# A change to a kernel

A Trainium2 kernel in Tile for eight cores. Each change is traced through the code before it is run; then its result is given, and at the end why.

## The inputs

From the reference program:

~~~python
kernel_name = 'mk_adaln_d2_jaxref_r8_a22627'
~~~

The reference program's inputs, by name, type and shape, before any split over the cores:

~~~text
L0_attn_x: bfloat16 [1, 2048, 128]
L0_attn_time_decay: bfloat16 [128, 1]
L0_attn_time_first: bfloat16 [128, 1]
L0_attn_time_mix: bfloat16 [1, 1, 128]
L0_attn_Wk: bfloat16 [128, 128]
L0_attn_Wv: bfloat16 [128, 128]
L0_attn_Wr: bfloat16 [128, 128]
L0_attn_Wo: bfloat16 [128, 128]
L0_ffn_Wg: bfloat16 [128, 8]
L0_ffn_bg: bfloat16 [8]
L0_ffn_W1: bfloat16 [8, 128, 512]
L0_ffn_b1: bfloat16 [8, 512]
L0_ffn_W2: bfloat16 [8, 512, 128]
L0_ffn_b2: bfloat16 [8, 128]
L0_ffn_Ws1: bfloat16 [1, 128, 512]
L0_ffn_bs1: bfloat16 [1, 512]
L0_ffn_Ws2: bfloat16 [1, 512, 128]
L0_ffn_bs2: bfloat16 [1, 128]
L0_c: bfloat16 [1, 128]
L0_wmod: bfloat16 [128, 768]
L1_attn_Wq: bfloat16 [128, 128]
L1_attn_bq: bfloat16 [128]
L1_attn_Wk: bfloat16 [128, 128]
L1_attn_bk: bfloat16 [128]
L1_attn_Wv: bfloat16 [128, 128]
L1_attn_bv: bfloat16 [128]
L1_ffn_router_w: bfloat16 [8, 128]
L1_ffn_wg: bfloat16 [8, 128, 512]
L1_ffn_wu: bfloat16 [8, 128, 512]
L1_ffn_wd: bfloat16 [8, 512, 128]
L1_c: bfloat16 [1, 128]
L1_wmod: bfloat16 [128, 768]
~~~

## The kernel

This version passes the check below. Parts that the changes do not touch are left out, as marked.

~~~python
import math
from contextlib import ExitStack
import ml_dtypes
import numpy as np
import concourse.bass as bass
from concourse import mybir
BF = mybir.dt.bfloat16
F32 = mybir.dt.float32
U32 = mybir.dt.uint32
I32 = mybir.dt.int32
A = mybir.AluOpType
AF = mybir.ActivationFunctionType
AX = mybir.AxisListType
ALL = [list(range(8))]
E60 = float(np.float32(math.exp(60.0)))
RANKS = {'l0_ups': -0.28, 'mod1': -1.26, 'prep': -0.01, ('bias', 0): -0.27, ('bias', 1): -0.06, ('tail', 0): -0.26, ('tail', 1): -0.44, ('proj', 0): -0.21, ('proj', 1): 0.23, ('tokens', 0): -0.08, ('tokens', 1): 0.37, ('bounds', 0): -0.16, ('bounds', 1): -0.34, ('shift', 0): -0.03, ('shift', 1): -0.41, ('check', 0): 0.03, ('check', 1): 0.0, ('moe', 0): -0.17, ('moe', 1): -0.21, ('combine', 0): -0.14, ('combine', 1): -0.25, ('ranks', 0, 0): 0.07, ('ranks', 0, 1): -0.19, ('ranks', 1, 0): -0.04, ('ranks', 1, 1): -0.05, 'gates1': 0.21, 'attend': -0.16, 'ups': 0.0}
class Loom:
    LAT = 0.2
    def __init__(self, **pools):
        self.free, self.events, self.chains = {}, {}, []
        self.pools = {k: [0.0] * n for k, n in pools.items()}
    def add(self, gen, rank=0.0, at=0.0):
        item = [at, rank, gen, None]
        if self.advance(item):
            self.chains.append(item)
    def sooner(self, a, ca, b, cb):
        return max(self.now, self.free.get(a, 0.0)) + ca <= max(self.now, self.free.get(b, 0.0)) + cb
    def advance(self, item):
        while True:
            self.now = item[0]
            h = next(item[2], None)
            if h is None:
                return False
            if h[0] == "set":
                self.events[h[1]] = item[0]
            elif h[0] == "delay":
                item[0] += h[1]
            elif h[0] == "put":
                self.pools[h[1]] = sorted(self.pools[h[1]] + [item[0]] * h[2])
            elif h[0] == "spawn":
                self.add(h[1], item[1], item[0])
            else:
                item[3] = h
                return True
    def run(self):
        while self.chains:
            best = None
            for it in self.chains:
                at, rank, _, h = it
                if h[0] == "wait":
                    if h[1] not in self.events:
                        continue
                    key = -1e9
                elif h[0] == "get":
                    if len(self.pools[h[1]]) < h[2]:
                        continue
                    key = max(at, self.pools[h[1]][h[2] - 1]) + rank
                else:
                    f = self.free.get(h[0], 0.0)
                    key = max(at, f) + rank - 0.1 * max(0.0, f - at)
                if best is None or key < best[0]:
# ... lines 62 to 65 left out
            if h[0] == "wait":
                it[0] = max(it[0], self.events[h[1]])
            elif h[0] == "get":
                it[0] = max(it[0], self.pools[h[1]][h[2] - 1])
                del self.pools[h[1]][: h[2]]
            else:
                t = max(it[0], self.free.get(h[0], 0.0)) + h[1]
                self.free[h[0]] = t
                it[0] = t + self.LAT
            if not self.advance(it):
                self.chains.remove(it)
def input_shard_spec():
    s = ("core_a", "core_b", "hbm")
    return {
        "L1_attn_Wq": (s, None),
        "L1_attn_bq": (s,),
        "L1_attn_Wk": (s, None),
        "L1_attn_bk": (s,),
        "L1_attn_Wv": (s, None),
        "L1_attn_bv": (s,),
    }
def kernel(tc, ins, outs):
    nc = tc.nc
    out = outs[0]
    V, S, G, T, SP = nc.vector, nc.scalar, nc.gpsimd, nc.tensor, nc.sync
    table = np.zeros((8, 128, 66), np.float32)
    for r in range(8):
        table[r, :, 0] = 1.0 if r > 0 else 0.0
        table[r, :, 1] = 1e-5
        for i in range(2):
# ... lines 96 to 113 left out
    def t_(shape, dt, name):
        return sb.tile(shape, dt, name=name)
    def big(shape, dt=F32):
        return ps.tile(shape, dt, name="big", bufs=2)
    def sm(shape, dt=F32):
        return ps.tile(shape, dt, name="sm", bufs=4)
    pid = SP.partition_id()
    X = t_([128, 3, 128], BF, "X")
# ... lines 122 to 126 left out
    V.memset(ones[:], 1.0)
    ident = t_([128, 128], BF, "ident")
    xd = ins["L0_attn_x"]
    WA = t_([128, 4, 128], BF, "WA")
# ... lines 131 to 137 left out
    S.dma_start(out=wmod[:, 0, :], in_=ins["L0_wmod"][:, :])
    S.dma_start(out=cols[:, 0:1], in_=ins["L0_c"][0, :].rearrange("(p o) -> p o", o=1))
    S.dma_start(out=cols[:, 1:2], in_=ins["L1_c"][0, :].rearrange("(p o) -> p o", o=1))
    G.dma_start(out=cols[:, 4:5], in_=ins["L0_attn_time_mix"][0, 0, :].rearrange("(p o) -> p o", o=1))
    G.dma_start(out=cols[:, 2:3], in_=ins["L0_attn_time_decay"][:, :])
    S.dma_start(out=WA[:, 0, :], in_=ins["L0_attn_Wk"][:, :])
    S.preload_act_table_set("natural_log_exp_and_others")
    G.dma_start(out=WA[:, 1, :], in_=ins["L0_attn_Wv"][:, :])
    G.affine_select(
        out=ident[:], in_=ones[:, 0:128], pattern=[[1, 128]], base=0, channel_multiplier=-1,
        compare_op=A.is_equal, fill=0.0,
    )
    G.dma_start(out=WA[:, 2, :], in_=ins["L0_attn_Wr"][:, :])
    G.dma_start(out=WA[:, 3, :], in_=ins["L0_attn_Wo"][:, :])
    G.dma_start(out=cols[:, 3:4], in_=ins["L0_attn_time_first"][:, :])
# ... lines 153 to 157 left out
    BG = t_([128, 8], BF, "BG")
# ... lines 159 to 165 left out
    def load_experts(a):
        SP.dma_start(out=W1[:, a : a + 2, :], in_=ins["L0_ffn_W1"][a : a + 2].rearrange("e d f -> d e f"))
        SP.dma_start(
            out=W2[:, a : a + 2, :, :],
            in_=ins["L0_ffn_W2"][a : a + 2].rearrange("e (p c) d -> p e c d", c=4),
        )
# ... lines 172 to 177 left out
    WQ = t_([16, 4, 128], BF, "WQ")
    bqc = t_([128, 1], BF, "bqc")
    V.memset(bqc[:], 0.0)
    BV = t_([128, 48], BF, "BV")
# ... lines 182 to 192 left out
    RW = [t_([39, 8, 128], BF, f"RW{t}") for t in range(2)]
# ... lines 194 to 209 left out
    G.affine_select(out=tri[:], in_=zt[:], pattern=[[-1, 128]], base=0, channel_multiplier=1,
                    compare_op=A.is_ge, fill=-1e30)
    G.affine_select(out=triT[:], in_=zt[:], pattern=[[1, 128]], base=0, channel_multiplier=-1,
                    compare_op=A.is_ge, fill=-1e30)
# ... lines 214 to 216 left out
    identf = t_([41, 41], F32, "identf")
    G.tensor_copy(out=identf[:], in_=ident[0:41, 0:41])
    sc_f = t_([128, 2], F32, "sc_f")
    th = t_([128, 2], F32, "th")
# ... lines 221 to 228 left out
    def modulation(l):
        pm = sm([128, 6])
        for i in range(6):
            T.matmul(pm[:, i : i + 1], lhsT=wmod[:, l, i * 128 : (i + 1) * 128], rhs=sc[:, l : l + 1], start=True, stop=True)
        V.scalar_tensor_tensor(out=modT[:, 6 * l : 6 * l + 6], in0=pm[:], scalar=0.5, in1=addc[:], op0=A.mult, op1=A.add)
# ... lines 234 to 244 left out
    def ln_stats(xt, n, meanwhile):
        st = wk.tile([128, 3, 6], F32, name="st")
        mv = wk.tile([128, 3, 2], F32, name="mv")
        rs = wk.tile([128, 3], F32, name="rs")
# ... lines 249 to 252 left out
        S.activation(rs[:, 0:n], mv[:, 0:n, 1], AF.Ln, bias=tiny[:, 1:2])
        S.activation(rs[:, 0:n], rs[:, 0:n], AF.Exp, scale=-0.5)
        meanwhile()
        xh = wk.tile([128, 3, 128], BF, name="xh")
# ... lines 257 to 260 left out
    def warm(n):
        pd = big([128, 512])
        for _ in range(n):
            T.matmul(pd[:], lhsT=WTm[:, 0, :], rhs=WTm[:, 0:4, :].rearrange("p a b -> p (a b)"), start=True, stop=True)
    ET = mybir.EngineType
    order = tc.manual_schedule(engines={ET.DVE, ET.Activation, ET.PE, ET.Pool})
    order.__enter__()
    st = wk.tile([128, 3, 6], F32, name="st")
    mv = wk.tile([128, 3, 2], F32, name="mv")
    rs = wk.tile([128, 3], F32, name="rs")
    xh = wk.tile([128, 3, 128], BF, name="xh")
    def stats(i, p):
        V.bn_stats(out=st[0:p, i, :], in_=X[0:p, i, :])
        V.bn_aggr(out=mv[0:p, i, :], in_=st[0:p, i, :])
    def rstd(i0, i1, p):
        S.activation(rs[0:p, i0:i1], mv[0:p, i0:i1, 1], AF.Ln, bias=tiny[0:p, 1:2])
        S.activation(rs[0:p, i0:i1], rs[0:p, i0:i1], AF.Exp, scale=-0.5)
    def norm(i0, i1, p):
        for i in range(i0, i1):
            V.tensor_scalar(out=xh[0:p, i, :], in0=X[0:p, i, :], scalar1=mv[0:p, i, 0:1], scalar2=rs[0:p, i : i + 1],
                            op0=A.subtract, op1=A.mult)
# ... lines 282 to 284 left out
    V.tensor_scalar(out=th[:], in0=cols[:, 0:2], scalar1=-1.0, scalar2=80.0, op0=A.mult, op1=A.min)
    S.activation(th[:], th[:], AF.Exp)
    stats(0, 128)
    V.tensor_scalar(out=th[:], in0=th[:], scalar1=1.0, scalar2=0.5, op0=A.add, op1=A.mult)
    V.reciprocal(out=th[:], in_=th[:])
    stats(1, 128)
    rstd(0, 2, 128)
    V.tensor_copy(out=mixc[:, 0:1], in_=cols[:, 4:5])
    V.tensor_scalar(out=mixc[:, 1:2], in0=cols[:, 4:5], scalar1=-1.0, scalar2=1.0, op0=A.mult, op1=A.add)
    V.tensor_tensor(out=sc[:], in0=th[:], in1=cols[:, 0:2], op=A.mult)
    V.tensor_tensor(out=sc_f[:], in0=th[:], in1=cols[:, 0:2], op=A.mult)
    stats(2, 2)
    pw = sm([128, 4, 128], BF)
    for i in range(2):
        T.transpose(pw[:, i, :], WA[:, i, :], ident[:])
    norm(0, 2, 128)
    modulation(0)
    def mix(i):
        for k in range(2):
            S.activation(WTm[:, 2 * i + k, :], pw[:, i, :], AF.Copy, scale=mixc[:, k : k + 1])
    rstd(2, 3, 2)
    mix(0)
    V.tensor_scalar(out=scb[:, 0, :], in0=ones[:, 0:128], scalar1=sc_f[:, 0:1], scalar2=None, op0=A.mult)
    norm(2, 3, 2)
    mix(1)
    S.activation(ntd[:], cols[:, 2:3], AF.Exp)
    S.activation(dec0[:, 1:129], jrow[:], AF.Exp, scale=ntd[:, 0:1])
    S.activation(uu[:], cols[:, 3:4], AF.Exp)
    x1 = t_([128, 2, 128], F32, "x1")
    pt = sm([128, 2, 128], BF)
    ph_ = sm([128, 2], BF)
    for i in range(2):
        T.transpose(pt[:, i, :], xh[:, i, :], ident[:])
    T.transpose(ph_[:], xh[0:2, 2, :], ident[0:2, 0:2])
    hT = t_([128, 2, 129], BF, "hT0")
    V.tensor_scalar(out=hT[:, :, 1:129], in0=pt[:], scalar1=modT[:, 1:2], scalar2=modT[:, 0:1],
                    op0=A.mult, op1=A.add)
    V.tensor_scalar(out=hT[:, :, 0], in0=ph_[:], scalar1=modT[:, 1:2], scalar2=modT[:, 0:1],
                    op0=A.mult, op1=A.add)
    V.tensor_scalar(out=hT[:, 0, 0:1], in0=hT[:, 0, 0:1], scalar1=tab[:, 0:1], scalar2=None, op0=A.mult)
    V.tensor_scalar(out=dcy[:, :, 1:129], in0=ones[:].rearrange("p (i f) -> p i f", i=2), scalar1=dec0[:, 1:2],
                    scalar2=None, op0=A.mult)
    kvr = []
    def mixed(i):
        p = sm([128, 2, 128])
        T.matmul(p[:], lhsT=WTm[:, 2 * i, :], rhs=hT[:, :, 1:129], start=True, stop=False)
        T.matmul(p[:], lhsT=WTm[:, 2 * i + 1, :], rhs=hT[:, :, 0:128], start=False, stop=True)
        kvr.append(p)
    g_, o_ = gs[:, 0:2, :], gaB[:, 0:2, :]
    def gates0(i):
        V.tensor_scalar(out=g_[:, i], in0=pg0[:, i], scalar1=0.0, scalar2=-0.5, op0=A.is_ge, op1=A.add)
        V.scalar_tensor_tensor(out=o_[:, i], in0=o_[:, i], scalar=0.5, in1=g_[:, i], op0=A.max, op1=A.mult)
# ... lines 337 to 342 left out
    for i in range(2, 4):
        T.transpose(pw[:, i, :], WA[:, i, :], ident[:])
    kk = kkp[:, :, :, 1:129]
    gates0(0)
    S.activation(kk[:, 0], kvr[0][:], AF.Exp)
    for k in range(2):
        S.activation(WTm[:, 4 + k, :], pw[:, 2, :], AF.Copy, scale=mixc[:, k : k + 1])
    wst = t_([128, 2, 16], F32, "wst")
    S.activation(wst[:].rearrange("p i q -> p (i q)"), tab[:, 34:66], AF.Exp, scale=ntd[:, 0:1])
    mixed(2)
    inc = t_([128, 2, 2, 129], F32, "inc")
    esend = t_([128, 2, 2], F32, "esend")
    def scan(k):
        V.tensor_tensor_scan(out=inc[:, k].rearrange("p i f -> p (i f)"), data0=dcy[:].rearrange("p i f -> p (i f)"),
                             data1=kkp[:, k].rearrange("p i f -> p (i f)"), initial=0.0, op0=A.mult, op1=A.add)
    loc = t_([128, 2, 2, 128], F32, "loc")
    def local(eng, k):
        eng.scalar_tensor_tensor(out=loc[:, k, :, :], in0=kk[:, k], scalar=uu[:, 0:1], in1=inc[:, k, :, 0:128],
                                 op0=A.mult, op1=A.add)
    V.scalar_tensor_tensor(out=kk[:, 1], in0=kk[:, 0], scalar=E60, in1=kvr[1][:], op0=A.min, op1=A.mult)
    V.tensor_scalar(out=kk[:, 0], in0=kk[:, 0], scalar1=E60, scalar2=None, op0=A.min)
    scan(1)
    scan(0)
    V.tensor_copy(out=esend[:].rearrange("p i k -> p k i"), in_=inc[:, :, :, 128])
    er = t_([128, 2, 128], F32, "er")
    S.activation(er[:], kvr[2][:], AF.Exp, scale=-1.0)
    n_inc = cc.remote_dma_broadcast_einops(eall[:], esend[:].rearrange("p i k -> p (i k)"), remote_sem=cc.sems[0],
                                           repeat="R p f -> S p R f")
# ... lines 371 to 388 left out
    V.tensor_scalar(out=er[:], in0=er[:], scalar1=1e18, scalar2=1.0, op0=A.min, op1=A.add)
    local(V, 1)
    local(V, 0)
    G.tensor_tensor(out=wst[:].rearrange("p i q -> p (i q)"), in0=wst[:].rearrange("p i q -> p (i q)"),
                    in1=tab[:, 2:34], op=A.mult)
# ... lines 394 to 398 left out
    S.activation(er[:], er[:], AF.Ln)
    S.activation(er[:], er[:], AF.Exp, scale=-1.0)
    erb = t_([128, 256], BF, "erb")
    S.activation(erb[:], er[:].rearrange("p i f -> p (i f)"), AF.Copy)
    pd = big([128, 512])
    for _ in range(11):
        T.matmul(pd[:, 0:256], lhsT=WTm[:, 0, :], rhs=erb[:], start=True, stop=True)
    decr = t_([128, 2, 128], F32, "decr")
    V.scalar_tensor_tensor(out=loc[:, 1, :, :], in0=loc[:, 1, :, :], scalar=1e-11, in1=er[:], op0=A.mult, op1=A.mult)
    V.scalar_tensor_tensor(out=decr[:], in0=dec0[:, 0:128].unsqueeze(1).to_broadcast([128, 2, 128]), scalar=1e-11,
                           in1=er[:], op0=A.mult, op1=A.mult)
    cm = t_([128, 2, 2, 16], F32, "cm")
    V.tensor_tensor(out=cm[:], in0=eall[:].rearrange("p r (i k) -> p k (r i)", k=2).unsqueeze(2).to_broadcast([128, 2, 2, 16]),
                    in1=wst[:].unsqueeze(1).to_broadcast([128, 2, 2, 16]), op=A.mult)
    car = t_([128, 2, 2], F32, "car")
    V.tensor_reduce(out=car[:], in_=cm[:], axis=AX.X, op=A.add)
# ... lines 415 to 419 left out
        V.scalar_tensor_tensor(out=den[:, i, :], in0=dec0[:, 0:128], scalar=car[:, 0, i : i + 1], in1=loc[:, 0, i, :],
                               op0=A.mult, op1=A.add)
    for i in range(2):
        S.activation(den[:, i, :], den[:, i, :], AF.Ln, scale=1e-11, bias=tiny[:, 0:1])
    for i in range(2):
        S.activation(den[:, i, :], den[:, i, :], AF.Exp, scale=-1.0)
    for i in range(2):
        V.scalar_tensor_tensor(out=num[:, i, :], in0=decr[:, i, :], scalar=car[:, 1, i : i + 1], in1=loc[:, 1, i, :],
                               op0=A.mult, op1=A.add)
    V.tensor_tensor(out=WoT[:], in0=pw[:, 3, :], in1=gaB[:, 0, :], op=A.mult)
    for i in range(2):
        V.tensor_tensor(out=rw[:, i, :], in0=num[:, i, :], in1=den[:, i, :], op=A.mult)
        T.matmul(po[:, i, :], lhsT=rw[:, i, :], rhs=WoT[:], start=True, stop=True)
    V.tensor_tensor(out=x1[:, 0, :], in0=po[:, 0, :], in1=X[:, 0, :], op=A.add)
    warm(6)
    x1_ins = V.tensor_tensor(out=x1[:, 1, :], in0=po[:, 1, :], in1=X[:, 1, :], op=A.add)
    WG = t_([128, 8, 512], BF, "WG")
    WU = t_([128, 8, 512], BF, "WU")
    WD = t_([128, 8, 4, 128], BF, "WD")
    S.activation(WG[:, 0, 0:1], car[:, 0, 0:1], AF.Copy)
    for a in range(0, 8, 4):
        SP.dma_start(out=WG[:, a : a + 4, :], in_=ins["L1_ffn_wg"][a : a + 4].rearrange("e d f -> d e f"))
# ... lines 442 to 450 left out
    for t in range(2):
        pt = sm([128, 128], BF)
        T.transpose(pt[:], xh[:, t, :], ident[:])
        V.tensor_scalar(out=h2T[:, t, :], in0=pt[:], scalar1=modT[:, 4:5], scalar2=modT[:, 3:4], op0=A.mult, op1=A.add)
    acc = t_([128, 2, 128], F32, "acc")
# ... lines 456 to 461 left out
    HT = [t_([128, 8, 128], BF, f"HT{t}") for t in range(2)]
    h3T = t_([128, 2, 128], BF, "h3T")
    lm = Loom(sm=4, big=2, pT=4)
    def v(cost, name, **kw):
        yield "V", cost
        getattr(V, name)(**kw)
    def after(event, *gens):
        yield "wait", event
        for g in gens:
            yield from g
    def l0_logits():
# ... lines 473 to 478 left out
        yield from v(0.08, "tensor_copy", out=lg[:], in_=pl[:])
        yield "put", "sm", 1
        yield "V", 0.2
        for t in range(2):
            V.max(out=m8[:, t, :], in_=lg[:, t, :])
        yield "V", 0.2
        V.tensor_tensor(out=msk[:], in0=lg[:], in1=m8[:, :, 1:2].to_broadcast([128, 2, 8]), op=A.is_ge)
        V.tensor_tensor(out=lg[:], in0=lg[:], in1=m8[:, :, 0:1].to_broadcast([128, 2, 8]), op=A.subtract)
        yield "S", 0.11
        S.activation(lg[:], lg[:], AF.Tanh, scale=0.5)
        yield from v(0.08, "tensor_scalar", out=m8[:], in0=lg[:], scalar1=-1.0, scalar2=1.0, op0=A.mult, op1=A.add)
        yield from v(0.15, "reciprocal", out=m8[:], in_=m8[:])
# ... lines 491 to 494 left out
        V.tensor_tensor(out=lg[:], in0=lg[:], in1=msk[:], op=A.mult)
        V.tensor_tensor(out=gate[:, :, 0:8], in0=lg[:], in1=zz[:].unsqueeze(2).to_broadcast([128, 2, 8]), op=A.mult)
        yield "set", "gate"
        yield from v(0.08, "tensor_copy", out=gateb[:, :, 0:8], in_=gate[:, :, 0:8])
        yield "set", "gateb"
    def l0_ups():
        for n in range(18):
            t, e = n // 9, (8, 0, 1, 2, 3, 4, 5, 6, 7)[n % 9]
            pool = "sm" if n % 3 == 2 else "big"
            yield "get", pool, 1
            yield "T", 0.55
            ph = (sm if pool == "sm" else big)([128, 4, 128])
            for c in range(4):
                T.matmul(ph[:, c, :], lhsT=W1[:, e, c::4], rhs=h2T[:, t, :], start=True, stop=False)
                T.matmul(ph[:, c, :], lhsT=B1[:, e, c::4], rhs=ones[:, 0:128], start=False, stop=True)
            yield "spawn", l0_mid(n, t, e, pool, ph)
            if n == 1:
                yield "spawn", l0_logits()
    def l0_mid(n, t, e, pool, ph):
        yield "S", 0.48
        gh = wk.tile([128, 4, 128], BF, name="gh", bufs=8)
        S.activation(gh[:], ph[:], AF.Gelu)
        yield "put", pool, 1
        if n == 17:
            yield "spawn", table("exp_and_others", "exp")
        if e < 8:
            yield "wait", "gate"
        yield "get", "sm", 1
        yield "T", 0.28
        py = sm([128, 128])
        for c in range(4):
            T.matmul(py[:], lhsT=gh[:, c, :], rhs=W2[:, e, c, :], start=(c == 0), stop=(c == 3))
        if e < 8:
            yield "wait", ("acc", t, 8)
        yield "V", 0.26
        if e == 8:
            V.tensor_copy(out=acc[:, t, :], in_=py[:])
        else:
            V.scalar_tensor_tensor(out=acc[:, t, :], in0=py[:], scalar=gate[:, t, e : e + 1], in1=acc[:, t, :],
                                   op0=A.mult, op1=A.add)
        yield "put", "sm", 1
        yield "set", ("acc", t, e)
    def table(name, event):
        yield "S", 1.28
        S.preload_act_table_set(name)
        yield "set", event
    def l0_bias(t):
        yield "wait", "gateb"
# ... lines 543 to 545 left out
        pgt = sm([8, 128], BF)
        T.transpose(pgt[:], gateb[:, t, 0:8], ident[:])
        gT = wk.tile([9, 128], BF, name="gT")
        yield "V", 0.2
        V.memset(gT[:], 1.0)
        V.tensor_copy(out=gT[0:8, :], in_=pgt[:])
        yield "put", "sm", 1
        yield "get", "sm", 1
        yield "T", 0.1
        pb2 = sm([128, 128])
        T.matmul(pb2[:], lhsT=gT[:], rhs=B2[:], start=True, stop=True)
        yield from v(0.2, "tensor_tensor", out=acc[:, t, :], in0=pb2[:], in1=acc[:, t, :], op=A.add)
        yield "put", "sm", 1
        yield "set", ("bias", t)
    def ln(x, out, a, b):
        st = wk.tile([128, 6], F32, name="lst")
        mv = wk.tile([128, 2], F32, name="lmv")
        rs = wk.tile([128, 1], F32, name="lrs")
        xn = wk.tile([128, 128], BF, name="lxh")
# ... lines 565 to 568 left out
        G.tensor_tensor(out=rs[:], in0=rs[:], in1=nhalf[:, 0:1], op=A.pow)
# ... lines 570 to 572 left out
        pt = sm([128, 128], BF)
        T.transpose(pt[:], xn[:], ident[:])
        yield from v(0.25, "tensor_scalar", out=out, in0=pt[:], scalar1=modT[:, a : a + 1], scalar2=modT[:, b : b + 1],
                     op0=A.mult, op1=A.add)
        yield "put", "sm", 1
    def l0_tail(t):
        for e in range(8):
# ... lines 580 to 590 left out
        yield "delay", 1.5
        yield "set", ("HT", t)
    def mod1():
        yield "get", "sm", 1
        yield "T", 0.1
        pm = sm([128, 6])
        for i in range(6):
            T.matmul(pm[:, i : i + 1], lhsT=wmod[:, 1, i * 128 : (i + 1) * 128], rhs=sc[:, 1:2], start=True, stop=True)
        yield from v(0.07, "scalar_tensor_tensor", out=modT[:, 6:12], in0=pm[:], scalar=0.5, in1=addc[:], op0=A.mult, op1=A.add)
        yield "put", "sm", 1
        yield "set", "mod1"
    def gates1():
        yield "wait", ("ok", 0)
        yield "V", 0.2
        V.tensor_scalar(out=scb[:, 1, :], in0=ones[:, 0:128], scalar1=sc_f[:, 1:2], scalar2=None, op0=A.mult)
# ... lines 606 to 613 left out
        S.activation(o_, pg[:], AF.Abs)
        yield "put", "sm", 1
        yield from v(0.35, "scalar_tensor_tensor", out=o_, in0=o_, scalar=0.5, in1=g_, op0=A.max, op1=A.mult)
        yield "set", "ga1"
        yield "G", 0.2
        G.tensor_copy(out=gaBb[:], in_=gaB[:, 3, :])
        for e in range(8):
            yield "G", 1.1
            G.tensor_tensor(out=WD[:, e], in0=WD[:, e], in1=gaBb[:].unsqueeze(1).to_broadcast([128, 4, 128]), op=A.mult)
        yield "set", "WD"
    def prep():
        yield "get", "sm", 1
        yield "T", 0.3
        pq = sm([128, 4, 16], BF)
        for i in range(3):
            T.transpose(pq[:, i, :], WQ[:, i, :], ident[0:16, 0:16])
        T.transpose(pq[:, 3, 0:8], WQ[0:8, 3, :], ident[0:8, 0:8])
        yield "V", 0.4
        for i in range(2):
# ... lines 633 to 636 left out
        V.tensor_copy(out=wvT[:].rearrange("p (a b) -> p a b", a=3)[:, 0:2, :], in_=pq[:, 1::-1, :])
        V.tensor_copy(out=wvT[:, 32:48], in_=pq[:, 2, :])
        V.tensor_copy(out=rwT[:], in_=pq[:, 3, 0:8])
        yield "put", "sm", 1
        yield "V", 0.4
        for h in range(2):
            V.tensor_scalar(out=kz[:, h : h + 1], in0=iop[:], scalar1=float(64 * h + 8), scalar2=None, op0=A.is_equal)
        V.tensor_tensor(out=kz[:, 0:1], in0=kz[:, 0:1], in1=kz[:, 1:2], op=A.add)
        V.tensor_copy(out=bqc_f[:], in_=bqc[:])
        yield "set", "prep"
    RS8 = 1.0 / math.sqrt(8.0)
    SHIFT = 72.0 / RS8
    WINDOW = 148.0 / RS8
    NLB = 32
# ... lines 651 to 653 left out
    LB = t_([128, 16, 2], F32, "LB")
# ... lines 655 to 664 left out
    AT = [t_([128, 8, 16], F32, f"AT{t}") for t in range(2)]
    def R(h):
        return slice(64 * h, 64 * h + 64)
    def put_m(src, i0, n):
        for h in range(2):
            V.tensor_copy(out=Mp[:, i0 : i0 + n, 8 + 64 * h], in_=src[:, :, h])
    def put_stack(g, what, p):
        sl = slice(512 * g, 512 * g + 512)
        act = lm.sooner("S", 0.57, "V", 0.66 if ("ok", 0) not in lm.events else -0.9)
        yield ("S", 0.57) if act else ("V", 0.66)
        if what == 2:
            if act:
                S.activation(Qs[:, sl], p[:], AF.Identity, bias=bqc_f[:, 0:1])
            else:
                V.tensor_scalar(out=Qs[:, sl], in0=p[:], scalar1=bqc_f[:, 0:1], scalar2=None, op0=A.add)
        else:
            if act:
                S.activation(Ks[:, sl], p[:], AF.Identity, bias=kz[:, 0:1])
            else:
                V.tensor_scalar(out=Ks[:, sl], in0=p[:], scalar1=kz[:, 0:1], scalar2=None, op0=A.add)
    def project(g, w):
        yield "wait", "prep"
        yield "wait", ("HT", g // 2)
        yield "get", "sm", 1
        yield "T", 0.23
        p = sm([128, 512])
        T.matmul(p[:], lhsT=stk[:, w, :],
                 rhs=HT[g // 2][:].rearrange("p r f -> p (r f)")[:, 512 * (g % 2) : 512 * (g % 2) + 512], start=True, stop=True)
        for what in ((2,), (0,))[w]:
            yield from put_stack(g, what, p)
            yield "set", ("st", g, what)
        yield "put", "sm", 1
    def tokens(t):
        yield "wait", "prep"
# ... lines 699 to 706 left out
        S.activation(sq[:, t], pv_[:, :, 0:32], AF.Square)
        yield "spawn", sizes(t)
        yield "V", 0.2
        for h in range(2):
            V.tensor_copy(out=Vs[:, 8 * t : 8 * t + 8, h, 32 * h : 32 * h + 8], in_=pv_[:, :, 32 + 8 * h : 40 + 8 * h])
        yield "put", "sm", 1
        yield "set", ("V", t)
    def sizes(t):
        yield from v(0.33, "tensor_reduce", out=n2[:, t], in_=sq[:, t].rearrange("p j (x d) -> p j x d", x=4), axis=AX.X, op=A.add)
        yield from v(0.07, "tensor_reduce", out=kmx[:, t, :], in_=n2[:, t, :, 0:2].rearrange("p j h -> p h j"), axis=AX.X, op=A.max)
        if t:
            yield from v(0.07, "tensor_tensor", out=kmx[:, 1, :], in0=kmx[:, 0, :], in1=kmx[:, 1, :], op=A.max)
        yield from v(0.07, "tensor_scalar", out=cmx[:, t, 0:2], in0=kmx[:, t, :], scalar1=1.05, scalar2=None, op0=A.mult)
        yield "set", ("n2", t)
    def bounds(t, h):
        yield "wait", ("st", 0, 0)
# ... lines 723 to 731 left out
        yield from v(0.3, "tensor_reduce", out=LB[:, 8 * t + i0 : 8 * t + 8, h], in_=lb[:, i0:8, :], axis=AX.X, op=A.max)
        yield "put", "sm", 1
        yield "set", ("LB", t, h)
    def first():
        yield "wait", ("st", 0, 0)
        yield "wait", ("st", 0, 2)
        yield "get", "big", 1
        yield "T", 0.4
        lb = big([128, 2, 512])
        for h in range(2):
            T.matmul(lb[:, h, 0:128], lhsT=Qs[R(h), 0:128], rhs=Ks[R(h), 0:128], start=True, stop=False)
            T.matmul(lb[:, h, 0:128], lhsT=ident[:], rhs=tri[:], start=False, stop=True)
        yield from v(0.33, "tensor_reduce", out=LB[:, 0, :], in_=lb[:, :, 0:128], axis=AX.X, op=A.max)
        yield "put", "big", 1
        yield "set", "first"
    def shift(t):
        for h in range(2):
# ... lines 749 to 751 left out
        i0, n = 8 * t + 1 - t, 7 + t
        lm.add(check(t), K["check", t], lm.now)
        yield "V", 0.07 if t else 0.14
        if t == 0:
            V.tensor_scalar(out=nm[:, 0, :], in0=LB[:, 0, :], scalar1=-1.0, scalar2=None, op0=A.mult)
        V.tensor_scalar(out=nm[:, i0 : i0 + n, :], in0=LB[:, i0 : i0 + n, :], scalar1=-1.0, scalar2=-SHIFT, op0=A.mult, op1=A.add)
        yield "V", 0.14
        put_m(nm[:, 8 * t : 8 * t + 8, :], 8 * t, 8)
        for g in (2 * t, 2 * t + 1):
# ... lines 761 to 763 left out
            for j in range(4):
                T.transpose(pmt[:, 128 * j : 128 * j + 128], Mp[:, 4 * g + j, :], ident[:])
            sl = slice(512 * g, 512 * g + 512)
            yield from v(0.34, "tensor_tensor", out=Qm[:, sl], in0=pmt[:], in1=Qs[:, sl], op=A.add)
            yield "put", "sm", 1
        yield "set", ("Qm", t)
    def check(t):
        i0 = 1 - t
# ... lines 772 to 782 left out
        for k in range(4):
            T.transpose(pc[:, k, :], cmx[:, t, k : k + 1], ident[:])
        yield from v(0.6, "tensor_reduce", out=mx[:, t, :], in_=pc[:], axis=AX.X, op=A.max)
        yield "put", "sm", 1
        yield from v(0.07, "tensor_tensor", out=mx[:, t, 0:2], in0=mx[:, t, 0:2], in1=mx[:, t, 2:4], op=A.mult)
        yield from v(0.07, "tensor_reduce", out=mx[:, t, 0:1], in_=mx[:, t, 0:2], axis=AX.X, op=A.max)
# ... lines 789 to 796 left out
        settle(t)
        lm.free["V"] = max(lm.free["V"], lm.free["T"])
        yield "put", "sm", 1
        yield "set", ("ok", t)
    def settle(t):
        rv = nc.values_load(fl[t][0:1, 0:1], engines=[ET.PE, ET.DVE], min_val=0, max_val=1)
        with tc.If(rv > 0, preferred_fallthrough_block=False):
            true_max(t, sm([128, 512]))
    def true_max(t, s1):
        i0 = 8 * t + 1 - t
        n = 8 * t + 8 - i0
        tm = wk.tile([128, 8, 2], F32, name="tm")
        for i in range(i0, i0 + n):
            nch = i // 4 + 1
            pmx = wk.tile([128, 2, 4], F32, name="pmx")
            for h in range(2):
                for ch in range(nch):
                    w = min(512, 128 * (i + 1) - 512 * ch)
                    last = ch == nch - 1
                    T.matmul(s1[:, 0:w], lhsT=Qs[R(h), 128 * i : 128 * i + 128],
                             rhs=Ks[R(h), 512 * ch : 512 * ch + w], start=True, stop=not last)
                    if last:
                        T.matmul(s1[:, w - 128 : w], lhsT=ident[:], rhs=tri[:], start=False, stop=True)
                    V.tensor_reduce(out=pmx[:, h, ch : ch + 1], in_=s1[:, 0:w], axis=AX.X, op=A.max)
            V.tensor_reduce(out=tm[:, i - i0, :], in_=pmx[:, :, 0:nch], axis=AX.X, op=A.max)
        V.tensor_scalar(out=tm[:, 0:n, :], in0=tm[:, 0:n, :], scalar1=-1.0, scalar2=None, op0=A.mult)
        put_m(tm[:, 0:n, :], i0, n)
        pmt = s1[:, 0:256].bitcast(BF)
        for g in (2 * t, 2 * t + 1):
            for j in range(4):
                T.transpose(pmt[:, 128 * j : 128 * j + 128], Mp[:, 4 * g + j, :], ident[:])
            sl = slice(512 * g, 512 * g + 512)
            V.tensor_tensor(out=Qm[:, sl], in0=pmt[:], in1=Qs[:, sl], op=A.add)
    def attend():
        for g in range(4):
            yield "wait", ("ok", g // 2)
            yield "get", "sm", 1
            po = sm([128, 4, 128])
            js = list(range(4 * g + 4))
            if g < 2:
                js = js[4 * g :] + js[: 4 * g]
            yield "spawn", weigh(g, js, po)
            for k, j in enumerate(js):
                d = max(0, j - 4 * g)
                q0 = 128 * d
                diag = j >= 4 * g
                yield "get", "big", 1
                yield "T", 0.1 + 0.22 * (4 - d) / 4 + 0.2 * diag
                st_ = big([128, 2, 512])
                for h in range(2):
                    T.matmul(st_[:, h, q0:512], lhsT=Ks[R(h), 128 * j : 128 * j + 128],
                             rhs=Qm[R(h), 512 * g + q0 : 512 * g + 512], start=True, stop=not diag)
                if diag:
                    for h in range(2):
                        T.matmul(st_[:, h, q0 : q0 + 128], lhsT=ident[:], rhs=triT[:], start=False, stop=True)
                yield "spawn", expo(g, j, st_, q0)
                yield "set", ("go", g, k)
    pTs = {}
    def expo(g, j, st_, q0):
        yield "get", "pT", 1
        yield "S", 0.05 + 0.85 * (512 - q0) / 512
        pT = wk.tile([128, 2, 512], BF, name="pT", bufs=4)
        S.activation(pT[:, :, q0:512], st_[:, :, q0:512], AF.Exp, scale=RS8)
        yield "put", "big", 1
        pTs[g, j] = pT
        yield "set", ("p", g, j)
        if (g, j) == (3, 15):
            yield "spawn", table("silu_and_others", "silu")
    def weigh(g, js, po):
        yield "wait", ("V", g // 2)
        for k, j in enumerate(js):
            d = max(0, j - 4 * g)
            q0 = 128 * d
            yield "wait", ("p", g, j)
            yield "T", 2 * (0.22 * (4 - d) / 4 + 0.01)
            pT = pTs.pop((g, j))
            for h in range(2):
                T.matmul(po[:].rearrange("p q f -> p (q f)")[:, q0:512], lhsT=Vs[:, j, h, :], rhs=pT[:, h, q0:512],
                         start=(k == 0 and h == 0), stop=(k == 4 * g + 3 and h == 1))
            yield "put", "pT", 1
        n = 2 if g == 3 else 4
        for q in range(0, 4, n):
            yield "spawn", finish_att(g, q, n, po)
    def sent():
        lm.free["G"] += 1.4
    def finish_att(g, q, n, po):
        i = 4 * g + q
        yield from v(0.07 + 0.14 * n, "tensor_copy", out=ob[:, i : i + n, :], in_=po[0:41, q : q + n, :])
        if q + n == 4:
            yield "put", "sm", 1
        yield "get", "sm", 1
        yield "T", 0.15 * n
        tf = sm([128, 4, 64])
        for k in range(n):
            T.transpose(tf[:, k, 0:41], ob[:, i + k, :], identf[:])
        w = tf[:].rearrange("p q (h x) -> p q h x", h=2)[:, 0:n]
        rl = wk.tile([128, 4, 2, 1], F32, name="rl")
        yield from v(0.1, "reciprocal", out=rl[:, 0:n], in_=w[:, :, :, 8:9])
        yield from v(0.14, "tensor_tensor", out=att[:, i : i + n, :].rearrange("p q (h d) -> p q h d", h=2),
                     in0=w[:, :, :, 0:8], in1=rl[:, 0:n].to_broadcast([128, n, 2, 8]), op=A.mult)
        yield "put", "sm", 1
        yield "set", ("att", g, q)
    def exchange_att(t):
        for g in (2 * t, 2 * t + 1):
            for q in (0, 2) if g == 3 else (0,):
                yield "wait", ("att", g, q)
        yield "G", 0.4
        with tc.collective(replica_groups=ALL, shared_outs=[AT[t][:]], sems=1) as cc:
            n_inc = cc.remote_dma_broadcast_einops(
                AT[t][:], att[:, 8 * t : 8 * t + 8, :], remote_sem=cc.sems[0], rearrange="R p S f -> S p R f")
            cc.wait_inc(cc.sems[0], n_inc, acquire=[AT[t][:]])
        sent()
        yield "delay", 1.0
        yield from enter_moe(t)
    x3 = t_([128, 2, 128], F32, "x3")
    h4T = t_([128, 2, 128], BF, "h4T")
    oh = t_([128, 2, 2, 8], F32, "oh")
    ws = t_([128, 2, 2], F32, "ws")
    ohT = t_([39, 2, 2, 128], BF, "ohT")
    hh = t_([128, 8, 2, 4, 128], BF, "hh")
    cnt = t_([128, 2, 2, 4], F32, "cnt")
    c4 = t_([128, 2, 2], F32, "c4")
    rk = t_([128, 2, 2], F32, "rk")
    gw = t_([128, 2, 8], F32, "gw")
    y = t_([128, 2, 128], BF, "y")
    YA = [t_([128, 8, 128], BF, f"YA{t}") for t in range(2)]
    ov = out[0, :, :].rearrange("(i r p) d -> p i r d", i=2, p=128)
    ysb = t_([128, 2, 8, 128], BF, "ysb")
    Dg = t_([128, 2, 8, 128], BF, "Dg")
    gwb = t_([128, 2, 8], BF, "gwb")
    for t in range(2):
        SP.dma_start(out=RW[t][35:39, :, :], in_=tie_r_d[:, 1024 * t : 1024 * t + 1024].rearrange("p (r f) -> p r f", r=8))
    SP.dma_start(out=ohT[35:39, :, 0, :], in_=tie_l_d[bass.ds(pid * 4, 4), :].rearrange("p (t f) -> p t f", t=2))
    SP.dma_start(out=ohT[35:39, :, 1, :], in_=tie_l_d[bass.ds(pid * 4, 4), :].rearrange("p (t f) -> p t f", t=2))
    def enter_moe(t):
        x = x3[:, t, :]
        yield "wait", "ga1"
        yield from v(0.2, "tensor_tensor", out=x, in0=AT[t][:].rearrange("p r f -> p (r f)"), in1=gaB[:, 2, :], op=A.mult)
        yield from v(0.2, "tensor_tensor", out=x, in0=x, in1=x2[:, t, :], op=A.add)
        yield from ln(x, h4T[:, t, :], 10, 9)
        yield "set", ("h4T", t)
        yield "get", "sm", 1
        yield "T", 0.07
        pl = sm([128, 8])
        T.matmul(pl[:], lhsT=h4T[:, t, :], rhs=rwT[:], start=True, stop=True)
        m4 = wk.tile([128, 8], F32, name="m4")
        m5 = wk.tile([128, 8], F32, name="m5")
        ee = wk.tile([128, 8], F32, name="ee")
        jc = wk.tile([128, 8], F32, name="jc")
        s2 = wk.tile([128, 1], F32, name="s2")
        wq = wk.tile([128, 2], F32, name="wq")
        rr = wk.tile([128, 2], F32, name="rr")
        P3 = wk.tile([128, 2, 3], BF, name="P3")
        W3 = wk.tile([128, 2, 3, 8], BF, name="W3")
        yield from v(0.07, "max", out=m4[:], in_=pl[:])
        def picks():
            yield "V", 0.26
            for s in range(2):
                V.tensor_scalar(out=oh[:, t, s, :], in0=pl[:], scalar1=m4[:, s : s + 1], scalar2=None, op0=A.is_equal)
            yield "put", "sm", 1
            yield "set", ("picks", t)
            yield "V", 0.09
            V.tensor_copy(out=ohb[:, t, :, 0:24].rearrange("p s (a b) -> p s a b", a=3),
                          in_=oh[:, t, :, :].unsqueeze(2).to_broadcast([128, 2, 3, 8]))
        yield from v(0.13, "tensor_scalar", out=ee[:], in0=m4[:], scalar1=m4[:, 0:1], scalar2=None, op0=A.subtract)
        yield "spawn", picks()
        yield "S", 0.11
        S.activation(ee[:], ee[:], AF.Tanh, scale=0.5)
        yield from v(0.07, "tensor_scalar", out=m5[:], in0=ee[:], scalar1=-1.0, scalar2=1.0, op0=A.mult, op1=A.add)
        yield from v(0.12, "reciprocal", out=m5[:], in_=m5[:])
        yield from v(0.07, "scalar_tensor_tensor", out=ee[:], in0=ee[:], scalar=1.0, in1=m5[:], op0=A.add, op1=A.mult)
        yield from v(0.07, "scalar_tensor_tensor", out=jc[:], in0=ee[:], scalar=1.0, in1=coef[:], op0=A.mult, op1=A.mult,
                     accum_out=s2[:])
        yield from v(0.07, "reciprocal", out=s2[:], in_=s2[:])
        yield from v(0.13, "tensor_scalar", out=wq[:], in0=ee[:, 0:2], scalar1=s2[:, 0:1], scalar2=1.0, op0=A.mult, op1=A.add)
        yield "V", 0.2
        V.tensor_scalar(out=P3[:, :, 0], in0=wq[:], scalar1=-1.0, scalar2=None, op0=A.add)
        V.tensor_scalar(out=ws[:, t, :], in0=ee[:, 0:2], scalar1=s2[:, 0:1], scalar2=None, op0=A.mult)
        yield "V", 0.14
        V.scalar_tensor_tensor(out=rr[:], in0=wq[:], scalar=-1.0, in1=P3[:, :, 0], op0=A.add, op1=A.subtract)
        V.scalar_tensor_tensor(out=P3[:, :, 1], in0=wq[:], scalar=-1.0, in1=P3[:, :, 0], op0=A.add, op1=A.subtract)
        yield from v(0.07, "tensor_tensor", out=P3[:, :, 2], in0=rr[:], in1=P3[:, :, 1], op=A.subtract)
        yield "wait", ("picks", t)
        yield "V", 0.12
        V.tensor_tensor(out=W3[:], in0=oh[:, t, :, :].unsqueeze(2).to_broadcast([128, 2, 3, 8]),
                        in1=P3[:].unsqueeze(3).to_broadcast([128, 2, 3, 8]), op=A.mult)
        def columns():
            yield from v(0.07, "tensor_scalar", out=ohb[:, t, :, 32:35], in0=P3[:], scalar1=-1.0, scalar2=None, op0=A.mult)
            yield "get", "sm", 1
            yield "T", 0.15
            poh = sm([35, 2, 128], BF)
            for s in range(2):
                T.transpose(poh[:, s, :], ohb[:, t, s, 0:35], ident[:])
            yield from v(0.2, "tensor_copy", out=ohT[0:35, t, :, :], in_=poh[:])
            yield "put", "sm", 1
            yield "set", ("ohT", t)
        yield "get", "sm", 1
        yield "T", 0.15
        pwt = sm([24, 128])
        for s in range(2):
            T.matmul(pwt[:], lhsT=W3[:, s].rearrange("p a b -> p (a b)"), rhs=ident[:], start=(s == 0), stop=(s == 1))
        wsnd = wk.tile([24, 128], BF, name="wsnd")
        yield from v(0.2, "tensor_copy", out=wsnd[:], in_=pwt[:])
        yield "G", 0.4
        with tc.collective(replica_groups=ALL, shared_outs=[RW[t][0:24]], sems=1) as cc:
            n_inc = cc.remote_dma_broadcast_einops(RW[t][0:24], wsnd[:], remote_sem=cc.sems[0], repeat="R p f -> S p R f")
            cc.wait_inc(cc.sems[0], n_inc, acquire=[RW[t][0:24]])
        sent()
        yield "put", "sm", 1
        yield "spawn", columns()
        yield "delay", 1.3
        yield "set", ("RW", t)
    yy = []
    pus = {}
    done = [0, 0]
    def ups():
        yield "wait", ("p", 3, 14)
        yield "get", "big", 2
        yy.extend(big([128, 8, 128]) for t in range(2))
        yield "wait", "WD"
        for n in range(16):
            t, e = n // 8, n % 8
            yield "wait", ("h4T", t)
            yield "get", "sm", 2
            yield "T", 0.28
            pg = sm([128, 4, 128])
            for c in range(4):
                T.matmul(pg[:, c, :], lhsT=WG[:, e, c::4], rhs=h4T[:, t, :], start=True, stop=True)
            yield "spawn", mid(n, pg)
            yield "T", 0.28
            pu = sm([128, 4, 128])
            for c in range(4):
                T.matmul(pu[:, c, :], lhsT=WU[:, e, c::4], rhs=h4T[:, t, :], start=True, stop=True)
            pus[n] = pu
            yield "set", ("pu", n)
    def mid(n, pg):
        t, e = n // 8, n % 8
        yield "wait", "silu"
        yield "S", 0.48
        sg = wk.tile([128, 4, 128], BF, name="sg", bufs=4)
        S.activation(sg[:], pg[:], AF.Silu)
        yield "put", "sm", 1
        yield "wait", ("pu", n)
        if lm.free["S"] + 0.5 < lm.free.get("V", 0):
            yield "S", 0.48
            ub = wk.tile([128, 4, 128], BF, name="ub16", bufs=4)
            S.activation(ub[:], pus.pop(n)[:], AF.Copy)
            yield "put", "sm", 1
            yield from v(0.34, "tensor_tensor", out=hh[:, e, t, :, :], in0=ub[:], in1=sg[:], op=A.mult)
        else:
            yield from v(0.6, "tensor_tensor", out=hh[:, e, t, :, :], in0=pus.pop(n)[:], in1=sg[:], op=A.mult)
            yield "put", "sm", 1
        yield "T", 0.28
        for c in range(4):
            T.matmul(yy[t][:, e, :], lhsT=hh[:, e, t, c, :], rhs=WD[:, e, c, :], start=(c == 0), stop=(c == 3))
        done[t] += 1
        if done[t] == 8:
            yield "spawn", evac(t, 0)
            yield "spawn", evac(t, 4)
    def evac(t, e):
        if lm.free["S"] < lm.free["V"]:
            yield "S", 0.48
            S.activation(ysb[:, t, e : e + 4, :], yy[t][:, e : e + 4, :], AF.Copy)
        else:
            yield from v(0.6, "tensor_copy", out=ysb[:, t, e : e + 4, :], in_=yy[t][:, e : e + 4, :])
        yield "set", ("y", t, e)
    def ranks(i, h):
        yield "wait", ("ohT", i)
        yield "wait", ("RW", h)
        for s in range(2):
            for c in range(2):
                yield "get", "sm", 1
                yield "T", 0.23
                pr = sm([128, 512])
                T.matmul(pr[:], lhsT=ohT[:, i, s, :],
                         rhs=RW[h][:].rearrange("p r f -> p (r f)")[:, 512 * c : 512 * c + 512], start=True, stop=True)
                yield "spawn", count(i, h, s, c, pr)
    def count(i, h, s, c, pr):
        k = c if h == 0 else 3 - c
        if (h == 1 and c == 0) or (h == 0 and i == 1):
            yield "S", 0.57
            jk = wk.tile([128, 512], BF, name="jka")
            S.activation(jk[:], pr[:], AF.Sign, accum_out=cnt[:, i, s, k : k + 1])
        else:
            jk = wk.tile([128, 512], BF, name="jkv")
            yield from v(0.6, "scalar_tensor_tensor", out=jk[:], in0=pr[:], scalar=0.0,
                         in1=ones[:, 0:1].to_broadcast([128, 512]), op0=A.is_gt, op1=A.mult, accum_out=cnt[:, i, s, k : k + 1])
        yield "put", "sm", 1
        yield "set", ("cnt", i, h, s, c)
    def combine(t):
        for h in range(2):
            for s in range(2):
                for c in range(2):
                    yield "wait", ("cnt", t, h, s, c)
        r_ = rk[:, t, :]
        if t == 0:
            yield from v(0.07, "tensor_reduce", out=c4[:, t], in_=cnt[:, t, :, 0:3], axis=AX.X, op=A.add)
            yield from v(0.07, "scalar_tensor_tensor", out=r_, in0=c4[:, t, :], scalar=2.0, in1=cnt[:, t, :, 3], op0=A.mult, op1=A.add)
        else:
            yield from v(0.07, "tensor_reduce", out=c4[:, t], in_=cnt[:, t], axis=AX.X, op=A.add)
            yield from v(0.07, "tensor_tensor", out=r_, in0=c4[:, t, :], in1=cnt[:, t, :, 2], op=A.add)
        yield from v(0.07, "scalar_tensor_tensor", out=r_, in0=r_, scalar=(127.5, -896.5)[t], in1=ws[:, t, :], op0=A.is_lt, op1=A.mult)
        yield from v(0.13, "tensor_scalar", out=gw[:, t, :], in0=oh[:, t, 0, :], scalar1=rk[:, t, 0:1], scalar2=None, op0=A.mult)
        yield from v(0.13, "scalar_tensor_tensor", out=gwb[:, t, :], in0=oh[:, t, 1, :], scalar=rk[:, t, 1:2], in1=gw[:, t, :],
                     op0=A.mult, op1=A.add)
        yield "get", "sm", 1
        py = sm([128, 128])
        for e0 in range(0, 8, 4):
            yield "V", 0.35
            V.tensor_tensor(out=Dg[:, t, e0 : e0 + 4, :], in0=ident[:].unsqueeze(1).to_broadcast([128, 4, 128]),
                            in1=gwb[:, t, e0 : e0 + 4].unsqueeze(2).to_broadcast([128, 4, 128]), op=A.mult)
        for e0 in range(0, 8, 4):
            yield "wait", ("y", t, e0)
            yield "T", 0.28
            for e in range(e0, e0 + 4):
                T.matmul(py[:], lhsT=Dg[:, t, e, :], rhs=ysb[:, t, e, :], start=(e == 0), stop=(e == 7))
        yield from v(0.2, "tensor_tensor", out=y[:, t, :], in0=py[:], in1=x3[:, t, :], op=A.add)
        yield "put", "sm", 1
        yield "set", ("out", t)
    def publish():
        yield "wait", ("RW", 1)
        yield "G", 0.4
        with tc.collective(replica_groups=ALL, shared_outs=[YA[0][:], YA[1][:]], sems=2) as cc:
            n_inc = []
            for t in range(2):
                yield "wait", ("out", t)
                yield "G", 0.1
                n_inc.append(cc.remote_dma_broadcast_einops(YA[t][:], y[:, t, :], remote_sem=cc.sems[t], repeat="R p f -> S p R f"))
                yield "set", ("done", t)
            for t in range(2):
                cc.wait_inc(cc.sems[t], n_inc[t], acquire=[YA[t][:]])
                (SP, S)[t].dma_start(out=ov[:, t], in_=YA[t][:])
    K = RANKS
    lm.add(l0_ups(), K["l0_ups"])
    lm.add(after("gate", mod1()), K["mod1"])
    lm.add(after("gate", prep()), K["prep"])
    for t in range(2):
        lm.add(l0_bias(t), K["bias", t])
        lm.add(l0_tail(t), K["tail", t])
        for g in (2 * t, 2 * t + 1):
            lm.add(project(g, 1), K["proj", t])
            lm.add(project(g, 0), K["proj", t])
        lm.add(tokens(t), K["tokens", t])
        for h in range(2):
            lm.add(bounds(t, h), K["bounds", t])
        if t == 0:
            lm.add(first(), K["bounds", t])
        lm.add(shift(t), K["shift", t])
        lm.add(exchange_att(t), K["moe", t])
        lm.add(combine(t), K["combine", t])
        for h in range(2):
            lm.add(ranks(t, h), K["ranks", t, h])
    lm.add(gates1(), K["gates1"])
    lm.add(publish())
    lm.add(attend(), K["attend"])
    lm.add(ups(), K["ups"])
    lm.run()
    order.__exit__(None, None, None)
    es.close()
~~~

## The check

Each version is built for the chip and then run in the instruction-level simulator with its race detector on. The run must end, and the outputs must be finite and agree with the reference within bounds. A version can fail by a data race, a semaphore race, a deadlock, NaN or inf, wrong values, a read of memory that it has not written, or a refusal by the build. The simulator fills memory that was never written with NaN and refuses most reads of bytes that still belong to an earlier tile. Tile gives a tile its slot at its first write; tiles of one tag take their slots in the order in which the code first writes them, while other ready work may be reordered; a deadlock over slots is found when the kernel is built.

## Change 1, to the kernel above

~~~diff
--- before.py
+++ after.py
@@ -922,8 +922,7 @@
     YA = [t_([128, 8, 128], BF, f"YA{t}") for t in range(2)]
     ov = out[0, :, :].rearrange("(i r p) d -> p i r d", i=2, p=128)
     ysb = t_([128, 2, 8, 128], BF, "ysb")
-    Dg = t_([128, 2, 8, 128], BF, "Dg")
-    gwb = t_([128, 2, 8], BF, "gwb")
+    gwb = t_([128, 2, 8], F32, "gwb")
     for t in range(2):
         SP.dma_start(out=RW[t][35:39, :, :], in_=tie_r_d[:, 1024 * t : 1024 * t + 1024].rearrange("p (r f) -> p r f", r=8))
     SP.dma_start(out=ohT[35:39, :, 0, :], in_=tie_l_d[bass.ds(pid * 4, 4), :].rearrange("p (t f) -> p t f", t=2))
@@ -1043,6 +1042,10 @@
             S.activation(ub[:], pus.pop(n)[:], AF.Copy)
             yield "put", "sm", 1
             yield from v(0.34, "tensor_tensor", out=hh[:, e, t, :, :], in0=ub[:], in1=sg[:], op=A.mult)
+        elif lm.free["G"] + 1.2 < lm.free.get("V", 0):
+            yield "G", 1.2
+            G.tensor_tensor(out=hh[:, e, t, :, :], in0=pus.pop(n)[:], in1=sg[:], op=A.mult)
+            yield "put", "sm", 1
         else:
             yield from v(0.6, "tensor_tensor", out=hh[:, e, t, :, :], in0=pus.pop(n)[:], in1=sg[:], op=A.mult)
             yield "put", "sm", 1
@@ -1051,15 +1054,7 @@
             T.matmul(yy[t][:, e, :], lhsT=hh[:, e, t, c, :], rhs=WD[:, e, c, :], start=(c == 0), stop=(c == 3))
         done[t] += 1
         if done[t] == 8:
-            yield "spawn", evac(t, 0)
-            yield "spawn", evac(t, 4)
-    def evac(t, e):
-        if lm.free["S"] < lm.free["V"]:
-            yield "S", 0.48
-            S.activation(ysb[:, t, e : e + 4, :], yy[t][:, e : e + 4, :], AF.Copy)
-        else:
-            yield from v(0.6, "tensor_copy", out=ysb[:, t, e : e + 4, :], in_=yy[t][:, e : e + 4, :])
-        yield "set", ("y", t, e)
+            yield "set", ("yy", t)
     def ranks(i, h):
         yield "wait", ("ohT", i)
         yield "wait", ("RW", h)
@@ -1099,20 +1094,24 @@
         yield from v(0.13, "tensor_scalar", out=gw[:, t, :], in0=oh[:, t, 0, :], scalar1=rk[:, t, 0:1], scalar2=None, op0=A.mult)
         yield from v(0.13, "scalar_tensor_tensor", out=gwb[:, t, :], in0=oh[:, t, 1, :], scalar=rk[:, t, 1:2], in1=gw[:, t, :],
                      op0=A.mult, op1=A.add)
-        yield "get", "sm", 1
+        yield "wait", ("yy", t)
+        yield "spawn", gated(t)
+        yield "S", 0.75
+        for e in range(5, 8):
+            S.activation(ysb[:, t, e, :], yy[t][:, e, :], AF.Copy, scale=gwb[:, t, e : e + 1])
+        yield "wait", ("gated", t)
+        yield "get", "sm", 1
+        yield "T", 0.56
         py = sm([128, 128])
-        for e0 in range(0, 8, 4):
-            yield "V", 0.35
-            V.tensor_tensor(out=Dg[:, t, e0 : e0 + 4, :], in0=ident[:].unsqueeze(1).to_broadcast([128, 4, 128]),
-                            in1=gwb[:, t, e0 : e0 + 4].unsqueeze(2).to_broadcast([128, 4, 128]), op=A.mult)
-        for e0 in range(0, 8, 4):
-            yield "wait", ("y", t, e0)
-            yield "T", 0.28
-            for e in range(e0, e0 + 4):
-                T.matmul(py[:], lhsT=Dg[:, t, e, :], rhs=ysb[:, t, e, :], start=(e == 0), stop=(e == 7))
+        for e in range(8):
+            T.matmul(py[:], lhsT=ident[:], rhs=ysb[:, t, e, :], start=(e == 0), stop=(e == 7))
         yield from v(0.2, "tensor_tensor", out=y[:, t, :], in0=py[:], in1=x3[:, t, :], op=A.add)
         yield "put", "sm", 1
         yield "set", ("out", t)
+    def gated(t):
+        yield from v(0.75, "tensor_tensor", out=ysb[:, t, 0:5, :], in0=yy[t][:, 0:5, :],
+                     in1=gwb[:, t, 0:5].unsqueeze(2).to_broadcast([128, 5, 128]), op=A.mult)
+        yield "set", ("gated", t)
     def publish():
         yield "wait", ("RW", 1)
         yield "G", 0.4
~~~

### Trace

1. The hunks, in diff order.
 - Tiles: `Dg` (`[128, 2, 8, 128]` BF) is removed; `gwb` stays `[128, 2, 8]` but becomes F32.
 - `mid`: a new `elif` branch issues `G.tensor_tensor` from `pus.pop(n)` and `sg` into `hh[:, e, t]`, then puts one "sm" token.
 - `mid` end and `evac`: the two spawns of `evac` and the generator itself go; the event `("yy", t)` is set instead of `("y", t, e)`.
 - `combine`: the `Dg` products go. It waits for `("yy", t)`, spawns `gated(t)`, issues three ScalarE scaled copies of `yy[t][:, 5:8]`, waits for `("gated", t)`, takes one "sm" and issues eight matmuls with `ident`.
 - `gated(t)`: one VectorE product of `yy[t][:, 0:5]` and `gwb[:, t, 0:5]` into `ysb[:, t, 0:5]`.

2. Tiles. Space: `Dg` held 2*8*128*2 = 4096 bytes per partition, and `gwb` grows from 32 to 64 bytes, so SBUF use falls. All printed readers of `Dg` are in the removed lines. `gwb` is written by `out=gwb[:, t, :]` in `combine` before the new readers, which follow it in the same generator or in the spawned `gated`. As F32 it can be a ScalarE per-partition scale. Nothing fails here.

3. The arithmetic of `combine`. Before, the sum was over e of diag(gwb[e]) times ysb[e], with `Dg` as `lhsT`. Now `ysb[:, t, e]` already holds yy[e] times gwb[e] per partition, and `lhsT=ident[:]` adds the eight slices. At e=0 `start` is true, at e=4 neither flag is true, at e=7 `stop` is true. The result is the same sum with one rounding to bf16 per product. Both operands are BF and the output is 128 fp32 columns, within one bank. Values are as wanted.

4. Is every slice of `ysb` written before the matmuls? `gated` writes e=0..4 through `0:5`; the loop `range(5, 8)` writes 5, 6, 7. The matmuls read 0..7. The wait on `("gated", t)` puts the VectorE instruction earlier in emission, and the ScalarE copies are emitted earlier in `combine` itself; Tile derives the semaphores from those tile accesses. Every slice has a writer.

5. Can the two readers of `yy[t]` collide? `big([128, 8, 128])` in fp32 is 4096 bytes, two banks: slices 0..3 in the first, 4..7 in the second. VectorE reads slice 4 and ScalarE reads 5..7, so both touch the second bank in all four quadrants. The Trainium skill's PSUM page says that even two reads by different engines in one bank and quadrant collide. Tile, however, serialises any same-bank pair of two engines within a tensor, and `yy[t]` is one tile. The pair gets a wait, which costs time only.

6. Does a Loom wait never get its event? `done[t]` reaches 8 after the eighth `mid` of each t and sets `("yy", t)` once. `combine` holds no "sm" token while it waits for it, which is safer than before, when it took "sm" ahead of the `y` waits. `gated` takes no token and ends with its `set`. `publish` still gets `("out", t)`. No cycle appears.

7. The new `elif` in `mid`. The operand is `in0=pus.pop(n)[:]`. In `ups`, `pu = sm([128, 4, 128])` and `pus[n] = pu`, with `sm` returning `ps.tile(..., name="sm", bufs=4)`. The matmuls write `pu[:, c, :]`, and TensorE writes only to PSUM, so `pu` lies in PSUM. The new instruction is explicitly on `G = nc.gpsimd`, not on an engine-agnostic call that Tile could reroute. The PSUM page of the Trainium skill states that GpSimd has no PSUM read port and that a GpSimd op with a PSUM operand fails the back end's verifier. If the branch is taken once, the instruction is illegal.

8. Is it taken? The test runs in Python at build time: first `lm.free["S"] + 0.5 < lm.free.get("V", 0)` must be false, then `lm.free["G"] + 1.2 < lm.free.get("V", 0)` true. `lm.free` holds the absolute end of the last modelled work on the engine. An idle engine's value stays put, so the second test holds whenever G's last work ended over 1.2 before V's last work.

9. Early trip, n=0. `mid` waits for "silu", which is set after the last `expo` (3,15) plus 1.28 on S. Then S does 0.48 for `sg`, so `free["S"]` is recent and V is seldom more than 0.5 past it. V did `finish_att` evacuations near the end of attention. `ups` waits for "WD", so G's eight products of 1.1 have been modelled; G's other printed work is the first half's exchange and `wsnd` send. If these ended during groups 2 and 3, G is over 1.2 behind V at n=0, unless `exchange_att(1)` with its 0.4 plus 1.4 has already been modelled.

10. Middle and last trips. For n=8..15 each trip needs 0.56 of T for gates and ups, plus 0.28 for the down product, so eight trips span about 6.7. During this G has the power operation in `ln` before `h4T`, one `wsnd` send (0.4 plus 1.4), and publish's 0.4. V carries products of 0.6, counts of 0.6 and router work throughout. After the last of G's items V's end passes G's by more than 1.2 within two or three trips. S also advances 0.48 per trip, plus Sign counts of 0.57, so the first test fails on several of them: right after its own `sg` copy, `free["S"]` is near the current time. Some of sixteen trips meeting both conditions is very likely. Exact times rest partly on left-out lines of `run`, `ln` and `gates1`, so this is not a full proof.

11. The other operands of the new branch are fine: `sg` and `hh` are SBUF, and `sg` was written by ScalarE just before. `lm.free["G"]` exists, since `exchange_att` or `gates1` yields "G" earlier. The "sm" token is returned once on each branch.

12. Weighing. The rewritten combine closes in values, coverage and bank ordering. The GpSimd read of the PSUM tile `pu` is the one fault; it is independent of run-time timing once the branch is emitted, and it is met when the kernel is built, before any simulation. What remains open is only whether the Loom never picks the branch. The forecast is a refusal by the build.

Verdict before the run: the build refuses it (chance of passing: 9 in 100).

### Result

The version was refused by the build.

~~~text
ValueError: I-1778 (InstTensorTensor): ins[0], tensor 'sm_1759', is in PSUM, which the Pool engine (nc.gpsimd) cannot read or write, and the compiler refuses it. Issue this instruction on nc.vector or nc.scalar, or give it a tensor in SBUF
~~~

## Trying a fix

Step 7 found it: `sm_1759`, `ins[0]` of the refused InstTensorTensor I-1778, is `pus.pop(n)`, the PSUM tile `pu`, read on `nc.gpsimd`. A repair that keeps the product on `G` must hand `G` an SBUF operand. A ScalarE copy into `ub16` does, and keeps the product off VectorE; no other printed `G` call reads PSUM.

~~~diff
--- before.py
+++ after.py
@@ -1044,7 +1044,10 @@
             yield from v(0.34, "tensor_tensor", out=hh[:, e, t, :, :], in0=ub[:], in1=sg[:], op=A.mult)
         elif lm.free["G"] + 1.2 < lm.free.get("V", 0):
+            yield "S", 0.48
+            ub = wk.tile([128, 4, 128], BF, name="ub16", bufs=4)
+            S.activation(ub[:], pus.pop(n)[:], AF.Copy)
+            yield "put", "sm", 1
             yield "G", 1.2
-            G.tensor_tensor(out=hh[:, e, t, :, :], in0=pus.pop(n)[:], in1=sg[:], op=A.mult)
-            yield "put", "sm", 1
+            G.tensor_tensor(out=hh[:, e, t, :, :], in0=ub[:], in1=sg[:], op=A.mult)
         else:
             yield from v(0.6, "tensor_tensor", out=hh[:, e, t, :, :], in0=pus.pop(n)[:], in1=sg[:], op=A.mult)
~~~

GpSimd now reads only `ub` and `sg`, both in SBUF, and ScalarE evacuates `pu` before its token returns. `ub16` already has four slots, so space does not grow. The copy's Bf16 rounding is that of the first branch. The remaining risk is order: a slow product holds `sg` and `ub16` slots, and some products may be emitted inside the collective block of `publish`. Neither shows a certain cycle, so a pass is likelier than not. Chance of passing: 77 in 100.

The patched version passed the check.

The run confirms that `G` accepts the product once `ub` and `sg` are its inputs, and that the rewritten `combine` passes with it; the patched version was not run on a chip. The patch cures the fault. It gives up the product straight from `pu` and adds a ScalarE copy, which the `elif` test on `lm.free["G"]` does not count. The pass does not show how often the branch is taken.

## Why change 1 failed

The deciding rule is in the Trainium skill's PSUM page: GpSimd can neither read nor write PSUM. Before the change both paths of `mid` kept it: VectorE or ScalarE read `pu`, and both have PSUM access. The `elif` is evaluated by Python while the kernel is generated, so taking it once for any n is enough for the refusal.

On a chip. The build refuses this version, so no program exists and nothing reaches a chip.

The trace in hindsight. The forecast was right. Step 7 decided it by tracing the operand to the "sm" pool; steps 8 to 10 estimated whether the branch is emitted.

Two slips in the estimates do not touch the verdict. Step 10 counts the power operation in `ln` among G's work during the trips n=8..15, but `ups` waits for `("h4T", t)`, which `enter_moe` sets after `ln`, so that operation comes before those trips. Step 9 gives G's other printed work as the first half's exchange and `wsnd` send, which leaves out the 0.2 copy into `gaBb` and the power operation in `ln`.

Steps 9 and 10 were estimates that leaned on left-out lines. The refusal settles that the branch was taken at least once. The patched version keeps the rewritten `combine` and `gated`, so its pass supports steps 3 to 6 in the simulator.

To carry over. When a change issues an instruction on `nc.gpsimd`, follow each operand, inputs and output, back to its pool, and check that a build-time scheduling condition cannot emit the instruction with a PSUM tile.
